# A change to a kernel

A Trainium2 kernel in raw Bass. Each change is traced through the code before it is run; then its result is given, and at the end why.

## The inputs

From the reference program:

~~~python
kernel_name = 'mk_vit_tower_d1_tok_img512_r4_0a3ec5'
~~~

The reference program's inputs, by name, type and shape:

~~~text
x: float32 [64, 3, 224, 224]
L0_tok_w: float32 [128, 768]
L0_tok_b: float32 [128]
L0_attn_Wq: float32 [512, 128]
L0_attn_Wkv: float32 [1024, 128]
L0_attn_Wo: float32 [128, 512]
L0_ffn_router_w: float32 [11, 128]
L0_ffn_W1: float32 [6, 128, 341]
L0_ffn_b1: float32 [6, 341]
L0_ffn_W2: float32 [6, 341, 128]
L0_ffn_b2: float32 [6, 128]
~~~

## The kernel

This version passes the check below. Parts that the changes do not touch are left out, as marked.

~~~python
import concourse.bass as bass
from concourse import mybir
from contextlib import ExitStack
P = 128
F32 = mybir.dt.float32
F32R = mybir.dt.float32r
U32 = mybir.dt.uint32
I32 = mybir.dt.int32
ALU = mybir.AluOpType
ACT = mybir.ActivationFunctionType
AX = mybir.AxisListType
IMAGES, CHANNELS, SIDE, PATCH = 64, 3, 224, 16
GRID = SIDE // PATCH
PLACES = GRID * GRID
D = 128
K_PATCH = CHANNELS * PATCH * PATCH
KT = K_PATCH // P
ROWS8 = P // PATCH
HEADS, DH = 8, 64
PAIRS = HEADS // 2
EXPERTS, FF, PARTS = 6, 341, 11
FT = -(-EXPERTS * FF // P)
FPAD = FT * P
FEW = EXPERTS // 2
FT_FEW = -(-FEW * FF // P)
EPS = 1e-5
MASKED = -1000000.0
TILES = PLACES * IMAGES // P
HALF_W = GRID // 2
CHUNKS = TILES // HALF_W
BODY = 2 * HALF_W
AHEAD = 3
PACK = AHEAD + 1
BEHIND = 2
START = BEHIND + 1
TURNS = (TILES - PACK - START) // BODY
HALVES = 2
SUMS = GRID - 1
IPAIRS = IMAGES // 2
PT = 2 * PLACES
HP = PLACES // 2
class Tile:
    def __init__(self, turn, k):
        self.turn, self.k = turn, k
    def plus(self, d):
        return Tile(self.turn, self.k + d)
    def count(self, per, extra):
        return self.turn * (per * BODY) + (per * self.k + extra)
    def looped(self):
        return not isinstance(self.turn, int)
    def real(self):
        return self.looped() or 0 <= self.k < TILES
def norms(n):
    first, second = n.plus(AHEAD).real(), n.plus(-1).real()
    return slice(0 if first else 1, 2 if second else 1)
def until(eng, sem, value):
    if not isinstance(value, int) or value > 0:
        eng.wait_ge(sem, value)
def steps(eng, step):
    for n in range(-PACK, START):
        step(Tile(0, n))
    with eng.Fori(0, TURNS) as turn:
        for n in range(START, START + BODY):
            step(Tile(turn, n))
    for n in range(START + TURNS * BODY, TILES + BEHIND):
        step(Tile(0, n))
class Pair:
    def __init__(self, turn, k):
        self.turn, self.k = turn, k
    def plus(self, d):
        return Pair(self.turn, self.k + d)
    def count(self, per, extra):
        return self.turn * (2 * per) + (per * self.k + extra)
    def number(self):
        return self.k if isinstance(self.turn, int) else None
    def first(self):
        return self.number() == 0
    def last(self):
        return self.number() == IPAIRS - 1
def pairs(eng, pair):
    for k in range(2):
        pair(Pair(0, k))
    with eng.Fori(0, (IPAIRS - 4) // 2) as turn:
        for k in range(2, 4):
            pair(Pair(turn, k))
    for k in range(IPAIRS - 2, IPAIRS):
        pair(Pair(0, k))
def build(nc, x, tok_w, tok_b, wq, wkv, wo, router_w, w1, b1, w2, b2, part_w, out):
    h1_dram = nc.dram_tensor("h1_dram", (IMAGES, PLACES, D), F32, kind="Internal").ap()
    ctx = ExitStack()
    with ctx:
        def sb(name, shape, dt=F32, at=ctx):
            return at.enter_context(nc.sbuf_tensor(name, shape, dt))
        def sem(name):
            return ctx.enter_context(nc.semaphore(name))
        z2T = sb("z2T", [P, IMAGES, PLACES])
        w1_raw = sb("w1_raw", [P, FPAD])
        w2_raw = sb("w2_raw", [P, FT, D])
        ident = sb("ident", [P, P])
        b1_rows = sb("b1_rows", [FT, P])
        b1_col = sb("b1_col", [P, FT])
        b2_sb = sb("b2_sb", [EXPERTS, D])
        router_sb = sb("router_sb", [PARTS, D])
        routerT = sb("routerT", [P, PARTS])
        part_sb = sb("part_sb", [PARTS, EXPERTS])
        eps = sb("eps", [P, 1])
        onehot = sb("onehot", [EXPERTS, FPAD])
# ... lines 108 to 115 left out
        wq_raw = sb("wq_raw", [P, PAIRS, D], at=one)
        wk_raw = sb("wk_raw", [P, PAIRS, D], at=one)
        wv_raw = sb("wv_raw", [P, PAIRS, D], at=one)
        wo_raw = sb("wo_raw", [P, HEADS * DH], at=one)
# ... lines 120 to 158 left out
        ew = sb("ew", [EXPERTS, IMAGES], at=two)
        ew_unit = sb("ew_unit", [P, FT, IMAGES], at=two)
        b2w = sb("b2w", [P, IMAGES], at=two)
        late_w = sb("late_w", [1, 2], at=two)
        late_used = sb("late_used", [1, 1], I32, at=two)
        ewp = sb("ewp", [P, 2, FT, 2], at=two)
# ... lines 165 to 174 left out
        bank = [ctx.enter_context(nc.psum_tensor(f"bank{i}", [P, 512], F32)) for i in range(8)]
        xT_ps = bank[0:2]
        wide = bank[2:4]
        s_ps, t_ps, y_ps, h_ps = bank[4:8]
        tw_in, bias_in, attn_w_in, mlp_w_in = sem("tw_in"), sem("bias_in"), sem("attn_w_in"), sem("mlp_w_in")
        x_in = [sem("x_in0"), sem("x_in1")]
        consts, zeroed, prep_pe, prep_ev, prep_hi = \
            sem("consts"), sem("zeroed"), sem("prep_pe"), sem("prep_ev"), sem("prep_hi")
        packed = sem("packed")
        xT_ready, xT_done = sem("xT_ready"), sem("xT_done")
        proj_ready, h0_done = sem("proj_ready"), sem("h0_done")
        stats_done = [sem("stats1_done"), sem("stats2_done")]
        moments_done, log_done, guess_done = sem("moments_done"), sem("log_done"), sem("guess_done")
        newton = sem("newton")
        z_ready, zT_ready, zT_done, zT_lo_done = \
            sem("z_ready"), sem("zT_ready"), sem("zT_done"), sem("zT_lo_done")
        kq_ready, kq_done = sem("kq_ready"), sem("kq_done")
        vw_ready, vw_done = sem("vw_ready"), sem("vw_done")
        s_ready, masked, max_done, shifted, exp_done, sum_done, inv_done, p_ready = \
            sem("s_ready"), sem("masked"), sem("max_done"), sem("shifted"), sem("exp_done"), \
            sem("sum_done"), sem("inv_done"), sem("p_ready")
        pT_ready, pT_done, pv_ready, h1_done = sem("pT_ready"), sem("pT_done"), sem("pv_ready"), sem("h1_done")
        h1_saved = [sem("h1_saved0"), sem("h1_saved1")]
        z2_ready, z2T_ready, z2T_done = sem("z2_ready"), sem("z2T_ready"), sem("z2T_done")
        route_vec, route_pe, route_act, route_pool = \
            sem("route_vec"), sem("route_pe"), sem("route_act"), sem("route_pool")
        w_hi_done, w_lo_done = sem("w_hi_done"), sem("w_lo_done")
        row_summed, second_gate = sem("row_summed"), sem("second_gate")
        zp_hi_done, zp_ready = sem("zp_hi_done"), sem("zp_ready")
        up_ready, gelu_done, gw_hi_done, gw_ready, down_done = \
            sem("up_ready"), sem("gelu_done"), sem("gw_hi_done"), sem("gw_ready"), sem("down_done")
        late_vec, late_known, ewp_ready = sem("late_vec"), sem("late_known"), sem("ewp_ready")
        yT_done, o_ready, o_done = sem("yT_done"), sem("o_ready"), sem("o_done")
        h1_loaded = [sem("h1_loaded0"), sem("h1_loaded1")]
        o_saved = [sem("o_saved0"), sem("o_saved1")]
        block = ctx.enter_context(nc.Block())
        def load_x(eng, r, half):
            for a in range(2):
                src = x[:, :, bass.ds((2 * r + a) * PATCH, PATCH), half * HALF_W * PATCH:(half + 1) * HALF_W * PATCH]
                src = src.rearrange("b c y w -> b c y w")
                for c in range(CHANNELS):
                    eng.dma_start(xbuf[a * IMAGES:(a + 1) * IMAGES, half, c * PATCH:(c + 1) * PATCH, :],
                                  src[:, c, :, :]).then_inc(x_in[half], 16)
        X_DMAS = 2 * CHANNELS * 16
        def by_use(eng, mlp):
            used = eng.value_load(late_used[0:1, 0:1], min_val=0, max_val=1)
            with eng.If(used < 1):
                mlp(FT_FEW)
            with eng.Else():
                mlp(FT)
        @block.sync
        def _(sp):
            load_x(sp, 0, 0)
            sp.wait_ge(attn_w_in, 4 * 16)
            load_x(sp, 0, 1)
            def save_h1(m):
                sp.wait_ge(h1_done, m.count(1, 1))
                r2 = m.k // GRID * 2
                w = m.k % GRID
                for a in range(2):
                    place = m.turn * (2 * GRID) + ((r2 + a) * GRID + w)
                    sp.dma_start(h1_dram[:, bass.ds(place, 1), :].rearrange("b o d -> b (o d)"),
                                 h1[a * IMAGES:(a + 1) * IMAGES, m.k % 2, :]).then_inc(h1_saved[m.k % 2], 16)
            def step(n):
                m = n.plus(AHEAD)
                if m.real() and m.k % HALF_W == HALF_W - 1 and (m.looped() or m.k + BODY < TILES):
                    sp.wait_ge(packed, m.count(2, 2))
                    load_x(sp, m.turn + (m.k // BODY + 1), m.k // HALF_W % 2)
                if n.plus(-1).real():
                    save_h1(n.plus(-1))
            steps(sp, step)
            for k in range(2):
                sp.wait_ge(h1_saved[k], 32 * TILES // 2)
            def load_h1(j):
                if j.number() not in (0, 1):
                    sp.wait_ge(o_done, j.count(1, -1))
                for b in range(2):
                    img = j.count(2, b)
                    sp.dma_start(h1_in[:, j.k % 2, 2 * b:2 * b + 2, :],
                                 h1_dram[bass.ds(img, 1), :, :].rearrange("o (p a) d -> (o p) a d", a=2)
                                 ).then_inc(h1_loaded[j.k % 2], 16)
            def save(j):
                sp.wait_ge(o_done, j.count(1, 1))
                for b in range(2):
                    img = j.count(2, b)
                    sp.dma_start(out[bass.ds(img, 1), :, :].rearrange("o (p a) d -> (o p) a d", a=2),
                                 o_sb[:, j.k % 2, 2 * b:2 * b + 2, :]).then_inc(o_saved[j.k % 2], 16)
            def pair(j):
                load_h1(j)
                if not j.first():
                    save(j.plus(-1))
                if j.last():
                    save(j)
            pairs(sp, pair)
            for k in range(2):
                sp.wait_ge(o_saved[k], 32 * IPAIRS // 2)
        @block.gpsimd
        def _(pool):
            pool.memset(ident[:, :], 0.0).then_inc(zeroed, 1)
            pool.memset(mask[:, :, :], 3.0e38).then_inc(zeroed, 1)
            pool.memset(eps[:, :], EPS).then_inc(consts, 1)
            pool.memset(b1_rows[:, :], 0.0).then_inc(zeroed, 1)
            pool.memset(w1_raw[:, EXPERTS * FF:FPAD], 0.0).then_inc(zeroed, 1)
            pool.memset(w2_raw[:, FT - 1, :], 0.0).then_inc(zeroed, 1)
            pool.wait_ge(zeroed, 5)
            pool.affine_select(out=ident[:, :], in_=ident[:, :], compare_op=ALU.not_equal, fill=1.0,
                               base=0, pattern=[[-1, P]], channel_multiplier=1).then_inc(consts, 1)
            for a in range(2):
                pool.wait_ge(consts, 2 + a)
                m = mask[a * IMAGES:(a + 1) * IMAGES, :, :]
                pool.affine_select(out=m, in_=m, compare_op=ALU.is_ge, fill=MASKED, base=0,
                                   pattern=[[0, HEADS], [-1, IMAGES]], channel_multiplier=1).then_inc(consts, 1)
            pool.wait_ge(consts, 4)
            pool.memset(onehot[:, :], 1.0).then_inc(route_pool, 1)
            pool.iota(places[:, :], pattern=[[1, PARTS]], base=0, channel_multiplier=0,
                      allow_small_or_imprecise_dtypes=True).then_inc(route_pool, 1)
            pool.wait_ge(route_pool, 2)
            pool.affine_select(out=onehot[:, :], in_=onehot[:, :], compare_op=ALU.is_ge, fill=0.0, base=0,
                               pattern=[[1, FPAD]], channel_multiplier=-FF).then_inc(route_pool, 1)
            pool.wait_ge(route_pool, 3)
            pool.affine_select(out=onehot[:, :], in_=onehot[:, :], compare_op=ALU.is_ge, fill=0.0, base=FF - 1,
                               pattern=[[-1, FPAD]], channel_multiplier=FF).then_inc(route_pool, 1)
            pool.memset(late_expert[:, :], 1.0).then_inc(route_pool, 1)
            pool.wait_ge(route_pool, 5)
            pool.affine_select(out=late_expert[:, :], in_=late_expert[:, :], compare_op=ALU.is_ge, fill=0.0,
                               base=-FEW, pattern=[[0, 1]], channel_multiplier=1).then_inc(route_pool, 1)
            def step(n):
                b = n.k % 2
                if n.real():
                    pool.wait_ge(max_done, n.count(1, 1))
                    pool.tensor_tensor(sm[:, b, :, :], sm[:, b, :, :],
                                       smax[:, b, :].unsqueeze(2).to_broadcast([P, HEADS, IMAGES]),
                                       ALU.subtract).then_inc(shifted, 1)
                if n.real():
                    pool.wait_ge(inv_done, n.count(1, 1))
                    pool.tensor_tensor(pe_[:, b, :, :], pe_[:, b, :, :],
                                       sinv[:, b, :].unsqueeze(2).to_broadcast([P, HEADS, IMAGES]),
                                       ALU.mult).then_inc(p_ready, 1)
            steps(pool, step)
# ... lines 314 to 316 left out
            pool.wait_ge(w_hi_done, 1)
            pool.tensor_tensor(w1_lo[:, :], w1_raw[:, :], w1_hi[:, :].bitcast(F32), ALU.subtract).then_inc(w_lo_done, 1)
            pool.wait_ge(w_hi_done, 2)
            pool.tensor_tensor(w2_lo[:, :, :], w2_raw[:, :, :], w2_hi[:, :, :].bitcast(F32), ALU.subtract).then_inc(w_lo_done, 1)
            def mlp(tiles):
                def weigh(j, t):
                    pool.wait_ge(gelu_done, j.count(tiles, t + 1))
                    if not (j.first() and t < 4):
                        pool.wait_ge(down_done, j.count(tiles, t - 3))
                    if t == 0:
                        pool.wait_ge(ewp_ready, j.count(1, 1))
                    pool.tensor_tensor(gw_hi[:, t % 4, :].rearrange("p (b s) -> p b s", b=2),
                                       g[:, t % 4, :].rearrange("p (b s) -> p b s", b=2),
                                       ewp[:, j.k % 2, t, :].unsqueeze(2).to_broadcast([P, 2, PLACES]),
                                       ALU.mult).then_inc(gw_hi_done, 1)
                def pair(j):
                    for t in range(tiles):
                        weigh(j, t)
                pairs(pool, pair)
            pool.wait_ge(late_known, 1)
            by_use(pool, mlp)
        @block.scalar
        def _(act):
            act.dma_start(tw_raw[:, :], tok_w).then_inc(tw_in, 16)
            act.dma_start(tok_bias[:, :], tok_b.partition_broadcast(P)).then_inc(bias_in, 16)
            for dst, src in ((wq_raw, wq), (wk_raw, wkv[0:HEADS * DH, :]), (wv_raw, wkv[HEADS * DH:2 * HEADS * DH, :])):
                act.dma_start(dst[:, :, :], src.rearrange("(t p) j -> p t j", p=P)).then_inc(attn_w_in, 16)
            act.dma_start(wo_raw[:, :], wo).then_inc(attn_w_in, 16)
            act.wait_ge(zeroed, 5)
            act.wait_ge(x_in[0], X_DMAS)
            full = (FT - 1) * P
            rest = EXPERTS * FF - full
            act.dma_start(w1_raw[:, 0:EXPERTS * FF].rearrange("p (e f) -> p e f", e=EXPERTS),
                          w1.rearrange("e d f -> d e f")).then_inc(mlp_w_in, 16)
            w2_rows = w2.rearrange("e f d -> (e f) d")
            act.dma_start(w2_raw[:, 0:FT - 1, :], w2_rows[0:full, :].rearrange("(t p) d -> p t d", p=P)).then_inc(mlp_w_in, 16)
            act.dma_start(w2_raw[0:rest, FT - 1, :], w2_rows[full:full + rest, :]).then_inc(mlp_w_in, 16)
            b1_flat = b1.rearrange("e f -> (e f)")
            act.dma_start(b1_rows[0:FT - 1, :], b1_flat[0:full].rearrange("(t p) -> t p", p=P)).then_inc(mlp_w_in, 16)
            act.dma_start(b1_rows[FT - 1:FT, 0:rest], b1_flat[full:full + rest].rearrange("(o p) -> o p", o=1)).then_inc(mlp_w_in, 16)
            act.dma_start(b2_sb[:, :], b2).then_inc(mlp_w_in, 16)
            act.dma_start(router_sb[:, :], router_w).then_inc(mlp_w_in, 16)
            act.dma_start(part_sb[:, :], part_w).then_inc(mlp_w_in, 16)
            nc.scalar.preload_act_table_set("natural_log_exp_and_others")
            for i in range(2):
                act.wait_ge(prep_pe, i + 1)
                act.activation(twT[:, 3 * i:3 * i + 3, :], bank[i][:, 0:3 * P].rearrange("p (k e) -> p k e", e=D),
                               ACT.Copy).then_inc(prep_ev, 1)
            for q in range(2):
                act.wait_ge(prep_pe, 4 + q)
                act.activation(qk_hi[:, q, :, :], bank[4 + q][:, :].rearrange("p (k e) -> p k e", e=D),
                               ACT.Copy, scale=DH ** -0.5).then_inc(prep_hi, 1)
            def guess_rstd(n):
                w = norms(n)
                act.wait_ge(moments_done, n.count(1, AHEAD + 1))
                act.activation(lnv[:, w, :], moments[:, w, 1:2], ACT.Ln, bias=eps[:, 0:1]).then_inc(log_done, 1)
                act.wait_ge(log_done, n.count(1, AHEAD + 1))
                act.activation(guess[:, w, :], lnv[:, w, :], ACT.Exp, scale=-0.5).then_inc(guess_done, 1)
            def take_x(m, h):
                act.wait_ge(xT_ready, m.count(2, h + 1))
                until(act, proj_ready, m.count(1, 0))
                act.activation(xT[:, h, :, :], xT_ps[h][:, 0:3 * P].rearrange("p (k t) -> p k t", t=P),
                               ACT.Copy).then_inc(xT_done, 1)
            def take_vw(n, a):
                act.wait_ge(vw_ready, n.count(2, a + 1))
                if a == 0:
                    until(act, pv_ready, n.count(1, -1))
                act.activation(vw[:, n.k % 2, a, :, :], wide[a][:, :].rearrange("p (t f) -> p t f", f=D),
                               ACT.Copy).then_inc(vw_done, 1)
            def take_kq(m, i):
                act.wait_ge(kq_ready, m.count(2, i + 1))
                if i == 0:
                    until(act, s_ready, m.count(1, 0))
                act.activation(kq[:, 2 * i:2 * i + 2, :, :],
                               wide[i % 2][:, :].rearrange("p (h a t) -> p h a t", a=2, t=P),
                               ACT.Copy).then_inc(kq_done, 1)
# ... lines 393 to 426 left out
            steps(act, step)
            act.wait_ge(mlp_w_in, 8 * 16)
            act.wait_ge(p_ready, TILES)
            act.wait_ge(h1_saved[0], 32 * TILES // 2)
            act.wait_ge(h1_saved[1], 32 * TILES // 2)
            act.activation(w1_hi[:, :], w1_raw[:, :], ACT.Copy).then_inc(w_hi_done, 1)
            act.activation(w2_hi[:, :, :], w2_raw[:, :, :], ACT.Copy).then_inc(w_hi_done, 1)
            act.wait_ge(route_vec, 3)
            act.activation(gate[:, 1, 0:PARTS], gate[:, 0, 0:PARTS], ACT.Exp, bias=gate[:, 2, 8:9]).then_inc(route_act, 1)
            def mlp(tiles):
                def gelu(j, t):
                    act.wait_ge(up_ready, j.count(tiles, t + 1))
                    if not (j.first() and t < 4):
                        act.wait_ge(gw_ready, j.count(tiles, t - 3))
                    act.activation(g[:, t % 4, :], bank[t % 4][:, 0:PT], ACT.Gelu,
                                   bias=b1_col[:, t:t + 1]).then_inc(gelu_done, 1)
                def split_z(j):
                    until(act, up_ready, j.count(tiles, -tiles))
                    act.activation(zp_hi[:, j.k % 2, :],
                                   z2T[:, bass.ds(j.count(2, 0), 2), :].rearrange("p b t -> p (b t)"),
                                   ACT.Copy).then_inc(zp_hi_done, 1)
                def take_y(j):
                    act.wait_ge(down_done, j.count(tiles, tiles))
                    if not j.first():
                        act.wait_ge(o_ready, j.count(1, 0))
                    for b in range(2):
                        act.activation(yT[:, j.k % 2, b * PLACES:(b + 1) * PLACES],
                                       bank[4 + j.k % 2][:, b * PLACES:(b + 1) * PLACES], ACT.Identity,
                                       bias=b2p[:, j.k % 2, b:b + 1]).then_inc(yT_done, 1)
                def pair(j):
                    for t in range(tiles):
                        gelu(j, t)
                        if t == 1 and not j.last():
                            split_z(j.plus(1))
                        if t == 3 and not j.first():
                            take_y(j.plus(-1))
                    if j.last():
                        take_y(j)
                pairs(act, pair)
            act.activation(zp_hi[:, 0, :], z2T[:, 0:2, :].rearrange("p b t -> p (b t)"), ACT.Copy).then_inc(zp_hi_done, 1)
            act.wait_ge(route_vec, 19)
            act.wait_ge(late_known, 1)
            act.wait_ge(prep_ev, 9)
            by_use(act, mlp)
        @block.tensor
        def _(pe):
            def mm3(o, a_hi, a_lo, b_hi, b_lo, start, stop):
                pe.matmul(o, a_hi, b_hi, start=start, stop=False)
                pe.matmul(o, a_lo, b_hi, start=False, stop=False)
                return pe.matmul(o, a_hi, b_lo, start=False, stop=stop)
            pe.wait_ge(consts, 4)
            pe.wait_ge(tw_in, 16)
            for i in range(2):
                for k in range(3):
                    mm = pe.transpose(bank[i][:, k * P:(k + 1) * P], tw_raw[:, (3 * i + k) * P:(3 * i + k + 1) * P], ident[:, :])
                mm.then_inc(prep_pe, 1)
            pe.wait_ge(attn_w_in, 4 * 16)
            for t in range(PAIRS):
                mm = pe.transpose(bank[2][:, t * P:(t + 1) * P], wo_raw[:, t * P:(t + 1) * P], ident[:, :])
            mm.then_inc(prep_pe, 1)
            for q in range(2):
                for t in range(PAIRS):
                    r = slice(q * DH, (q + 1) * DH)
                    mm = pe.matmul(bank[4 + q][:, t * P:(t + 1) * P], wk_raw[r, t, :], wq_raw[r, t, :], start=True, stop=True)
                mm.then_inc(prep_pe, 1)
            pe.wait_ge(prep_ev, 5)
            for q in range(2):
                for t in range(PAIRS):
                    r = slice(q * DH, (q + 1) * DH)
                    mm = pe.matmul(bank[6 + q][:, t * P:(t + 1) * P], wv_raw[r, t, :], woT[r, t, :], start=True, stop=True)
                mm.then_inc(prep_pe, 1)
            pe.wait_ge(prep_ev, 7)
            def turn_x(m, h):
                pe.wait_ge(packed, m.count(2, h + 1))
                until(pe, xT_done, m.count(2, h - 1))
                for k in range(3):
                    row = (3 * h + k) * ROWS8
                    mm = pe.transpose(xT_ps[h][:, k * P:(k + 1) * P],
                                      patch[:, m.k % 2, row:row + ROWS8, :].rearrange("p r c -> p (r c)"), ident[:, :])
                mm.then_inc(xT_ready, 1)
            def project(m, h):
                pe.wait_ge(xT_done, m.count(2, h + 1))
                if h == 0:
                    until(pe, h0_done, m.count(1, 0))
                    until(pe, z2T_done, m.count(2, -2 * 5))
                for k in range(h * KT // 2, (h + 1) * KT // 2):
                    mm = pe.matmul(h_ps[:, 0:D], xT[:, h, k % 3, :], twT[:, k, :], start=(k == 0), stop=(k == KT - 1))
                if h == 1:
                    mm.then_inc(proj_ready, 1)
            def turn_z(m):
                pe.wait_ge(z_ready, m.count(1, 1))
                until(pe, h1_done, m.count(1, -3))
                pe.transpose(y_ps[:, 0:P], z[:, m.k % 2, :], ident[:, :]).then_inc(zT_ready, 1)
            def keys(m, i):
# ... lines 521 to 527 left out
                for q in range(2):
                    mm = mm3(wide[i % 2][:, q * 2 * P:(q + 1) * 2 * P], qk_hi[:, q, i, :], qk_lo[:, q, i, :],
                             zT_hi[:, :, :].rearrange("p a t -> p (a t)"), zT_lo[:, :, :].rearrange("p a t -> p (a t)"),
                             True, True)
                mm.then_inc(kq_ready, 1)
            def values(n, a):
                if n.k % 2 == 0:
                    pe.wait_ge(kq_done, n.count(2, a + 3))
                else:
                    pe.wait_ge(vw_done, n.count(2, a - 1))
                lhs = zT[:, n.k % HALF_W, a * IMAGES:(a + 1) * IMAGES]
                for q in range(2):
                    mm = pe.matmul(wide[a][q * IMAGES:(q + 1) * IMAGES, :], lhs, vo[:, q, :, :], start=True, stop=True)
                mm.then_inc(vw_ready, 1)
            def scores(n):
                pe.wait_ge(kq_done, n.count(2, 4 - n.k % 2 * 2))
                until(pe, masked, n.count(1, 0))
                for a in range(2):
                    t = slice(a * IMAGES, (a + 1) * IMAGES)
                    mm = pe.matmul(s_ps[t, :], zT[:, n.k % HALF_W, t], kq[:, :, n.k % 2, t], start=True, stop=True)
                mm.then_inc(s_ready, 1)
            def turn_p(m):
                pe.wait_ge(p_ready, m.count(1, 1))
                until(pe, pT_done, m.count(1, 0))
                for t in range(PAIRS):
                    mm = pe.transpose(t_ps[:, t * P:(t + 1) * P], pe_[:, m.k % 2, 2 * t:2 * t + 2, :].rearrange("p h k -> p (h k)"), ident[:, :])
                mm.then_inc(pT_ready, 1)
            def mix(m, h):
                if h == 0:
# ... lines 557 to 565 left out
                if h == 1:
                    mm.then_inc(pv_ready, 1)
            def turn_z2(m):
                pe.wait_ge(z2_ready, m.count(1, 1))
                h0_seen = m.count(1, 6) if m.looped() else min(m.k + 6, TILES)
                pe.wait_ge(h0_done, h0_seen)
                pe.transpose(h_ps[:, 0:P], z2[:, m.k % 2, :], ident[:, :]).then_inc(z2T_ready, 1)
# ... lines 573 to 607 left out
            steps(pe, step)
            pe.wait_ge(mlp_w_in, 8 * 16)
            pe.wait_ge(vw_done, 2 * TILES)
            pe.transpose(bank[3][:, 0:FT], b1_rows[:, :], ident[0:FT, 0:FT])
            pe.transpose(bank[3][:, 64:64 + PARTS], router_sb[:, :], ident[0:PARTS, 0:PARTS]).then_inc(prep_pe, 1)
            pe.wait_ge(prep_ev, 9)
            pe.wait_ge(route_vec, 1)
            pe.wait_ge(z2T_done, 2 * TILES)
            pe.matmul(bank[6][0:IMAGES, 0:PARTS], zsum[:, :], routerT[:, :], start=True, stop=True).then_inc(route_pe, 1)
            pe.wait_ge(route_vec, 13)
            pe.transpose(bank[6][0:PARTS, 0:IMAGES], gate[:, 7, 0:PARTS], ident[0:IMAGES, 0:IMAGES]).then_inc(route_pe, 1)
            pe.wait_ge(route_vec, 14)
            pe.matmul(bank[6][0:EXPERTS, 0:IMAGES], part_sb[:, :], gateT[:, :], start=True, stop=True).then_inc(route_pe, 1)
            pe.wait_ge(route_vec, 16)
            pe.wait_ge(route_pool, 6)
            pe.matmul(bank[7][0:1, 0:IMAGES], late_expert[:, :], ew[:, :], start=True, stop=True).then_inc(route_pe, 1)
            for t in range(FT):
                mm = pe.matmul(bank[4 + t // 8][:, t % 8 * IMAGES:(t % 8 + 1) * IMAGES], onehot[:, t * P:(t + 1) * P],
                               ew[:, :], start=True, stop=True)
            pe.matmul(bank[6][:, 0:IMAGES], b2_sb[:, :], ew[:, :], start=True, stop=True).then_inc(route_pe, 1)
            pe.wait_ge(w_lo_done, 2)
            def mlp(tiles):
                def up(j, t):
                    if t == 0:
                        pe.wait_ge(zp_ready, j.count(1, 1))
                    if not (j.first() and t < 4):
                        pe.wait_ge(gelu_done, j.count(tiles, t - 3))
                    f = slice(t * P, (t + 1) * P)
                    mm3(bank[t % 4][:, 0:PT], w1_hi[:, f], w1_lo[:, f], zp_hi[:, j.k % 2, :], zp_lo[:, j.k % 2, :],
                        True, True).then_inc(up_ready, 1)
                def down(j, t):
                    pe.wait_ge(gw_ready, j.count(tiles, t + 1))
                    if t == 0 and j.number() not in (0, 1):
                        pe.wait_ge(yT_done, j.count(2, -2))
                    mm = mm3(bank[4 + j.k % 2][:, 0:PT], w2_hi[:, t, :], w2_lo[:, t, :], gw_hi[:, t % 4, :],
                             gw_lo[:, t % 4, :], t == 0, t == tiles - 1)
                    mm.then_inc(down_done, 1)
                    return mm
                def turn_y(j):
                    pe.wait_ge(yT_done, j.count(2, 2))
                    if not j.first():
                        pe.wait_ge(o_done, j.count(1, 0))
                    for b in range(2):
                        for a in range(2):
                            c = 2 * b + a
                            mm = pe.transpose(bank[6][0:HP, c * D:(c + 1) * D],
                                              yT[:, j.k % 2, b * PLACES + a:(b + 1) * PLACES:2], ident[:, :])
                    mm.then_inc(o_ready, 1)
                lead = 3
                for t in range(lead):
                    up(Pair(0, 0), t)
                def pair(j):
                    for t in range(tiles):
                        if t + lead < tiles:
                            up(j, t + lead)
                        elif not j.last():
                            up(j.plus(1), t + lead - tiles)
                        down(j, t)
                        if t == 5 and not j.first():
                            turn_y(j.plus(-1))
                    if j.last():
                        turn_y(j)
                pairs(pe, pair)
            pe.wait_ge(route_vec, 19)
            pe.wait_ge(late_known, 1)
            by_use(pe, mlp)
        @block.vector
        def _(dve):
            dve.wait_ge(prep_pe, 3)
            dve.tensor_copy(woT[:, :, :], bank[2][:, :].rearrange("p (t f) -> p t f", f=D)).then_inc(prep_ev, 1)
            for q in range(2):
                dve.wait_ge(prep_hi, 1 + q)
                dve.scalar_tensor_tensor(out=qk_lo[:, q, :, :], in0=bank[4 + q][:, :].rearrange("p (k e) -> p k e", e=D),
                                         scalar=DH ** -0.5, in1=qk_hi[:, q, :, :].bitcast(F32), op0=ALU.mult,
                                         op1=ALU.subtract).then_inc(prep_ev, 1)
            for q in range(2):
                dve.wait_ge(prep_pe, 6 + q)
# ... lines 685 to 687 left out
            def newton_step(n):
# ... lines 689 to 699 left out
                dve.wait_ge(newton, n.count(3, 3 * AHEAD + 3))
            def norm_apply(which, src, dst, done):
                dve.tensor_scalar(dst, src, moments[:, which, 0:1], rstd[:, which, 0:1], ALU.subtract, ALU.mult).then_inc(done, 1)
            def pack(m, h):
                c, w = m.k // HALF_W % 2, m.k % HALF_W
                rows = slice(h * CHANNELS * PATCH // 2, (h + 1) * CHANNELS * PATCH // 2)
                if h == 0:
                    if w == 0:
                        dve.wait_ge(x_in[c], m.turn * X_DMAS + X_DMAS * (m.k // BODY + 1))
                    until(dve, xT_ready, m.count(2, -2))
                dve.tensor_copy(patch[:, m.k % 2, rows, :], xbuf[:, c, rows, w * PATCH:(w + 1) * PATCH]).then_inc(packed, 1)
# ... lines 711 to 760 left out
            def sum_row(c):
                span = slice(c * GRID, PLACES if c == SUMS - 1 else (c + 1) * GRID)
                return dve.tensor_reduce(zpart[:, :, c], z2T[:, :, span], AX.X, ALU.add)
            def step_and_sum(n):
                step(n)
                c = n.k - START - TURNS * BODY
                if not n.looped() and 0 <= c < SUMS - 1:
                    dve.wait_ge(z2T_done, 2 * BODY * (c // 2 + 1))
                    sum_row(c).then_inc(row_summed, 1)
            steps(dve, step_and_sum)
            rv = [0]
            def link(ins):
                rv[0] += 1
                ins.then_inc(route_vec, 1)
            dve.wait_ge(prep_pe, 8)
            dve.tensor_copy(b1_col[:, :], bank[3][:, 0:FT]).then_inc(prep_ev, 1)
            dve.tensor_copy(routerT[:, :], bank[3][:, 64:64 + PARTS]).then_inc(prep_ev, 1)
            dve.wait_ge(z2T_done, 2 * TILES)
            dve.wait_ge(p_ready, TILES)
            dve.wait_ge(h1_saved[0], 32 * TILES // 2)
            dve.wait_ge(h1_saved[1], 32 * TILES // 2)
            sum_row(SUMS - 1).then_inc(row_summed, 1)
            dve.wait_ge(row_summed, SUMS)
            link(dve.tensor_reduce(zsum[:, :], zpart[:, :, :], AX.X, ALU.add))
            dve.wait_ge(route_pe, 1)
            link(dve.tensor_scalar(gate[:, 0, 0:PARTS], bank[6][0:IMAGES, 0:PARTS], 1.0 / PLACES, None, ALU.mult))
            dve.wait_ge(route_vec, 2)
            link(dve.tensor_reduce(gate[:, 2, 8:9], gate[:, 0, 0:PARTS], AX.X, ALU.max, negate=True))
            dve.wait_ge(route_act, 1)
            link(dve.tensor_reduce(gate[:, 2, 9:10], gate[:, 1, 0:PARTS], AX.X, ALU.add))
            dve.wait_ge(route_vec, 4)
            link(dve.reciprocal(gate[:, 2, 10:11], gate[:, 2, 9:10]))
            dve.wait_ge(route_vec, 5)
            link(dve.tensor_scalar(gate[:, 3, 0:PARTS], gate[:, 1, 0:PARTS], gate[:, 2, 10:11], None, ALU.mult))
            dve.wait_ge(route_vec, 6)
            link(dve.max(gate[:, 4, 0:8], gate[:, 3, 0:PARTS]))
            dve.wait_ge(route_vec, 7)
            link(dve.max_index(gate_idx[:, :], gate[:, 4, 0:8], gate[:, 3, 0:PARTS]))
            link(dve.tensor_tensor(gate[:, 2, 11:12], gate[:, 4, 0:1], gate[:, 4, 1:2], ALU.add))
            dve.wait_ge(route_vec, 9)
            link(dve.reciprocal(gate[:, 2, 12:13], gate[:, 2, 11:12]))
            link(dve.tensor_copy(gate[:, 2, 14:16], gate_idx[:, 0:2]))
            dve.wait_ge(route_vec, 11)
            dve.wait_ge(route_pool, 2)
            link(dve.tensor_scalar(gate[:, 5, 0:PARTS], places[:, :], gate[:, 2, 14:15], gate[:, 4, 0:1], ALU.is_equal, ALU.mult))
            dve.tensor_scalar(gate[:, 6, 0:PARTS], places[:, :], gate[:, 2, 15:16], gate[:, 4, 1:2],
                              ALU.is_equal, ALU.mult).then_inc(second_gate, 1)
            dve.wait_ge(route_vec, 12)
            dve.wait_ge(second_gate, 1)
            dve.tensor_tensor(gate[:, 7, 0:PARTS], gate[:, 5, 0:PARTS], gate[:, 6, 0:PARTS], ALU.add).then_inc(second_gate, 1)
            dve.wait_ge(second_gate, 2)
            link(dve.tensor_scalar(gate[:, 7, 0:PARTS], gate[:, 7, 0:PARTS], gate[:, 2, 12:13], None, ALU.mult))
            dve.wait_ge(route_pe, 2)
            link(dve.tensor_copy(gateT[:, :], bank[6][0:PARTS, 0:IMAGES]))
            dve.wait_ge(route_pe, 3)
            link(dve.tensor_copy(ew_raw[:, :], bank[6][0:EXPERTS, 0:IMAGES]))
            dve.wait_ge(route_vec, 15)
            link(dve.scalar_tensor_tensor(out=ew[:, :], in0=ew_raw[:, :], scalar=1e-6, in1=ew_raw[:, :],
                                          op0=ALU.is_gt, op1=ALU.mult))
            dve.wait_ge(route_pe, 4)
            dve.tensor_reduce(late_w[:, 0:1], bank[7][0:1, 0:IMAGES], AX.X, ALU.add).then_inc(late_vec, 1)
            dve.wait_ge(late_vec, 1)
            dve.tensor_scalar(late_used[:, :], late_w[:, 0:1], 0.0, None, ALU.is_gt).then_inc(late_known, 1)
            dve.wait_ge(route_pe, 5)
            for i in range(2):
                link(dve.tensor_copy(ew_unit[:, 8 * i:8 * i + 8, :],
                                     bank[4 + i][:, :].rearrange("p (t b) -> p t b", b=IMAGES)))
            link(dve.tensor_copy(b2w[:, :], bank[6][:, 0:IMAGES]))
            dve.wait_ge(route_vec, 19)
            def weights_of(j):
                img = j.count(2, 0)
                dve.tensor_copy(b2p[:, j.k % 2, :], b2w[:, bass.ds(img, 2)])
                dve.tensor_copy(ewp[:, j.k % 2, :, :], ew_unit[:, :, bass.ds(img, 2)]).then_inc(ewp_ready, 1)
            def split_z(j):
                b = j.k % 2
                src = z2T[:, bass.ds(j.count(2, 0), 2), :].rearrange("p b t -> p (b t)")
                dve.wait_ge(zp_hi_done, j.count(1, 1))
                dve.tensor_tensor(zp_lo[:, b, :], src, zp_hi[:, b, :].bitcast(F32), ALU.subtract).then_inc(zp_ready, 1)
            def add_h1(j):
                dve.wait_ge(o_ready, j.count(1, 1))
                k = j.k // 2
                dve.wait_ge(h1_loaded[j.k % 2], j.turn * 32 + 32 * (k + 1))
                until(dve, o_saved[j.k % 2], j.turn * 32 + 32 * k)
                dve.tensor_tensor(o_sb[:, j.k % 2, :, :], bank[6][0:HP, :].rearrange("p (c d) -> p c d", d=D),
                                  h1_in[:, j.k % 2, :, :], ALU.add).then_inc(o_done, 1)
            def mlp(tiles):
                def weigh(j, t):
                    dve.wait_ge(gw_hi_done, j.count(tiles, t + 1))
                    if not (j.first() and t < 4):
                        dve.wait_ge(down_done, j.count(tiles, t - 3))
                    if t == 0:
                        dve.wait_ge(ewp_ready, j.count(1, 1))
                    for b in range(2):
                        s = slice(b * PLACES, (b + 1) * PLACES)
                        lo = dve.scalar_tensor_tensor(out=gw_lo[:, t % 4, s], in0=g[:, t % 4, s],
                                                      scalar=ewp[:, j.k % 2, t, b:b + 1],
                                                      in1=gw_hi[:, t % 4, s].bitcast(F32), op0=ALU.mult,
                                                      op1=ALU.subtract)
                    lo.then_inc(gw_ready, 1)
                def pair(j):
                    for t in range(tiles):
                        weigh(j, t)
                        if t == 2 and not j.last():
                            split_z(j.plus(1))
                        if t == 4 and not j.last():
                            weights_of(j.plus(1))
                        if t == 6 and not j.first():
                            add_h1(j.plus(-1))
                    if j.last():
                        add_h1(j)
                pairs(dve, pair)
            split_z(Pair(0, 0))
            weights_of(Pair(0, 0))
            by_use(dve, mlp)
_INS = ['x', 'L0_tok_w', 'L0_tok_b', 'L0_attn_Wq', 'L0_attn_Wkv', 'L0_attn_Wo', 'L0_ffn_router_w', 'L0_ffn_W1',
        'L0_ffn_b1', 'L0_ffn_W2', 'L0_ffn_b2']
_PARTITIONS = [(6,), (5, 1), (4, 2), (4, 1, 1), (3, 3), (3, 2, 1), (3, 1, 1, 1), (2, 2, 2), (2, 2, 1, 1),
               (2, 1, 1, 1, 1), (1, 1, 1, 1, 1, 1)]
def kernel(**inputs):
    import numpy as _np
    import concourse.bacc as _bacc
    from concourse import mybir as _mybir
    from concourse.bass_utils import run_bass_kernel_spmd as _run
    nc = _bacc.Bacc("TRN2", target_bir_lowering=False, num_devices=1)
    arrays, args = {}, []
    for name in _INS:
        a = _np.ascontiguousarray(inputs[name])
        arrays[f"in_{name}"] = a
        args.append(nc.dram_tensor(f"in_{name}", a.shape, _mybir.dt.from_np(a.dtype), kind="ExternalInput").ap())
    table = _np.zeros((PARTS, EXPERTS), dtype=_np.float32)
    for i, parts in enumerate(_PARTITIONS):
        for e, n in enumerate(parts):
            table[i, e] = n / 6
    arrays["in_part_w"] = table
    args.append(nc.dram_tensor("in_part_w", table.shape, F32, kind="ExternalInput").ap())
    out = nc.dram_tensor("out_0", (IMAGES, PLACES, D), F32, kind="ExternalOutput").ap()
# ... lines 897 to 900 left out
~~~

## The check

Each version is built for the chip and then run in the instruction-level simulator with its race detector on. The run must end, and the outputs must be finite and agree with the reference within bounds. A version can fail by a data race, a semaphore race, a deadlock, NaN or inf, wrong values, a read of memory that it has not written, or a refusal by the build. The simulator fills memory that was never written with NaN and refuses most reads of bytes that still belong to an earlier tile.

## Change 1, to the kernel above

~~~diff
--- before.py
+++ after.py
@@ -199,7 +199,7 @@
         route_vec, route_pe, route_act, route_pool = \
             sem("route_vec"), sem("route_pe"), sem("route_act"), sem("route_pool")
         w_hi_done, w_lo_done = sem("w_hi_done"), sem("w_lo_done")
-        row_summed, second_gate = sem("row_summed"), sem("second_gate")
+        row_summed, second_gate, unit_weights_done = sem("row_summed"), sem("second_gate"), sem("unit_weights_done")
         zp_hi_done, zp_ready = sem("zp_hi_done"), sem("zp_ready")
         up_ready, gelu_done, gw_hi_done, gw_ready, down_done = \
             sem("up_ready"), sem("gelu_done"), sem("gw_hi_done"), sem("gw_ready"), sem("down_done")
@@ -217,6 +217,7 @@
                                   src[:, c, :, :]).then_inc(x_in[half], 16)
         X_DMAS = 2 * CHANNELS * 16
         def by_use(eng, mlp):
+            eng.wait_ge(late_known, 1)
             used = eng.value_load(late_used[0:1, 0:1], min_val=0, max_val=1)
             with eng.If(used < 1):
                 mlp(FT_FEW)
@@ -224,9 +225,25 @@
                 mlp(FT)
         @block.sync
         def _(sp):
+            for dst, src in ((wq_raw, wq), (wk_raw, wkv[0:HEADS * DH, :]), (wv_raw, wkv[HEADS * DH:2 * HEADS * DH, :])):
+                sp.dma_start(dst[:, :, :], src.rearrange("(t p) j -> p t j", p=P)).then_inc(attn_w_in, 16)
+            sp.dma_start(wo_raw[:, :], wo).then_inc(attn_w_in, 16)
             load_x(sp, 0, 0)
-            sp.wait_ge(attn_w_in, 4 * 16)
             load_x(sp, 0, 1)
+            sp.wait_ge(zeroed, 5)
+            full = (FT - 1) * P
+            rest = EXPERTS * FF - full
+            sp.dma_start(w1_raw[:, 0:EXPERTS * FF].rearrange("p (e f) -> p e f", e=EXPERTS),
+                          w1.rearrange("e d f -> d e f")).then_inc(mlp_w_in, 16)
+            w2_rows = w2.rearrange("e f d -> (e f) d")
+            sp.dma_start(w2_raw[:, 0:FT - 1, :], w2_rows[0:full, :].rearrange("(t p) d -> p t d", p=P)).then_inc(mlp_w_in, 16)
+            sp.dma_start(w2_raw[0:rest, FT - 1, :], w2_rows[full:full + rest, :]).then_inc(mlp_w_in, 16)
+            b1_flat = b1.rearrange("e f -> (e f)")
+            sp.dma_start(b1_rows[0:FT - 1, :], b1_flat[0:full].rearrange("(t p) -> t p", p=P)).then_inc(mlp_w_in, 16)
+            sp.dma_start(b1_rows[FT - 1:FT, 0:rest], b1_flat[full:full + rest].rearrange("(o p) -> o p", o=1)).then_inc(mlp_w_in, 16)
+            sp.dma_start(b2_sb[:, :], b2).then_inc(mlp_w_in, 16)
+            sp.dma_start(router_sb[:, :], router_w).then_inc(mlp_w_in, 16)
+            sp.dma_start(part_sb[:, :], part_w).then_inc(mlp_w_in, 16)
             def save_h1(m):
                 sp.wait_ge(h1_done, m.count(1, 1))
                 r2 = m.k // GRID * 2
@@ -333,30 +350,11 @@
                     for t in range(tiles):
                         weigh(j, t)
                 pairs(pool, pair)
-            pool.wait_ge(late_known, 1)
             by_use(pool, mlp)
         @block.scalar
         def _(act):
             act.dma_start(tw_raw[:, :], tok_w).then_inc(tw_in, 16)
             act.dma_start(tok_bias[:, :], tok_b.partition_broadcast(P)).then_inc(bias_in, 16)
-            for dst, src in ((wq_raw, wq), (wk_raw, wkv[0:HEADS * DH, :]), (wv_raw, wkv[HEADS * DH:2 * HEADS * DH, :])):
-                act.dma_start(dst[:, :, :], src.rearrange("(t p) j -> p t j", p=P)).then_inc(attn_w_in, 16)
-            act.dma_start(wo_raw[:, :], wo).then_inc(attn_w_in, 16)
-            act.wait_ge(zeroed, 5)
-            act.wait_ge(x_in[0], X_DMAS)
-            full = (FT - 1) * P
-            rest = EXPERTS * FF - full
-            act.dma_start(w1_raw[:, 0:EXPERTS * FF].rearrange("p (e f) -> p e f", e=EXPERTS),
-                          w1.rearrange("e d f -> d e f")).then_inc(mlp_w_in, 16)
-            w2_rows = w2.rearrange("e f d -> (e f) d")
-            act.dma_start(w2_raw[:, 0:FT - 1, :], w2_rows[0:full, :].rearrange("(t p) d -> p t d", p=P)).then_inc(mlp_w_in, 16)
-            act.dma_start(w2_raw[0:rest, FT - 1, :], w2_rows[full:full + rest, :]).then_inc(mlp_w_in, 16)
-            b1_flat = b1.rearrange("e f -> (e f)")
-            act.dma_start(b1_rows[0:FT - 1, :], b1_flat[0:full].rearrange("(t p) -> t p", p=P)).then_inc(mlp_w_in, 16)
-            act.dma_start(b1_rows[FT - 1:FT, 0:rest], b1_flat[full:full + rest].rearrange("(o p) -> o p", o=1)).then_inc(mlp_w_in, 16)
-            act.dma_start(b2_sb[:, :], b2).then_inc(mlp_w_in, 16)
-            act.dma_start(router_sb[:, :], router_w).then_inc(mlp_w_in, 16)
-            act.dma_start(part_sb[:, :], part_w).then_inc(mlp_w_in, 16)
             nc.scalar.preload_act_table_set("natural_log_exp_and_others")
             for i in range(2):
                 act.wait_ge(prep_pe, i + 1)
@@ -464,8 +462,6 @@
                         take_y(j)
                 pairs(act, pair)
             act.activation(zp_hi[:, 0, :], z2T[:, 0:2, :].rearrange("p b t -> p (b t)"), ACT.Copy).then_inc(zp_hi_done, 1)
-            act.wait_ge(route_vec, 19)
-            act.wait_ge(late_known, 1)
             act.wait_ge(prep_ev, 9)
             by_use(act, mlp)
         @block.tensor
@@ -621,11 +617,6 @@
             pe.wait_ge(route_vec, 16)
             pe.wait_ge(route_pool, 6)
             pe.matmul(bank[7][0:1, 0:IMAGES], late_expert[:, :], ew[:, :], start=True, stop=True).then_inc(route_pe, 1)
-            for t in range(FT):
-                mm = pe.matmul(bank[4 + t // 8][:, t % 8 * IMAGES:(t % 8 + 1) * IMAGES], onehot[:, t * P:(t + 1) * P],
-                               ew[:, :], start=True, stop=True)
-            pe.matmul(bank[6][:, 0:IMAGES], b2_sb[:, :], ew[:, :], start=True, stop=True).then_inc(route_pe, 1)
-            pe.wait_ge(w_lo_done, 2)
             def mlp(tiles):
                 def up(j, t):
                     if t == 0:
@@ -656,6 +647,11 @@
                 lead = 3
                 for t in range(lead):
                     up(Pair(0, 0), t)
+                for t in range(tiles):
+                    mm = pe.matmul(bank[4 + t // 8][:, t % 8 * IMAGES:(t % 8 + 1) * IMAGES],
+                                   onehot[:, t * P:(t + 1) * P], ew[:, :], start=True, stop=True)
+                pe.matmul(bank[6][:, 0:IMAGES], b2_sb[:, :], ew[:, :], start=True, stop=True).then_inc(route_pe, 1)
+                pe.wait_ge(w_lo_done, 2)
                 def pair(j):
                     for t in range(tiles):
                         if t + lead < tiles:
@@ -668,8 +664,7 @@
                     if j.last():
                         turn_y(j)
                 pairs(pe, pair)
-            pe.wait_ge(route_vec, 19)
-            pe.wait_ge(late_known, 1)
+            pe.wait_ge(w_lo_done, 1)
             by_use(pe, mlp)
         @block.vector
         def _(dve):
@@ -821,12 +816,6 @@
             dve.tensor_reduce(late_w[:, 0:1], bank[7][0:1, 0:IMAGES], AX.X, ALU.add).then_inc(late_vec, 1)
             dve.wait_ge(late_vec, 1)
             dve.tensor_scalar(late_used[:, :], late_w[:, 0:1], 0.0, None, ALU.is_gt).then_inc(late_known, 1)
-            dve.wait_ge(route_pe, 5)
-            for i in range(2):
-                link(dve.tensor_copy(ew_unit[:, 8 * i:8 * i + 8, :],
-                                     bank[4 + i][:, :].rearrange("p (t b) -> p t b", b=IMAGES)))
-            link(dve.tensor_copy(b2w[:, :], bank[6][:, 0:IMAGES]))
-            dve.wait_ge(route_vec, 19)
             def weights_of(j):
                 img = j.count(2, 0)
                 dve.tensor_copy(b2p[:, j.k % 2, :], b2w[:, bass.ds(img, 2)])
@@ -868,9 +857,16 @@
                             add_h1(j.plus(-1))
                     if j.last():
                         add_h1(j)
+                split_z(Pair(0, 0))
+                dve.wait_ge(route_pe, 5)
+                dve.tensor_copy(b2w[:, :], bank[6][:, 0:IMAGES])
+                for i in range(tiles // 8):
+                    ws = dve.tensor_copy(ew_unit[:, 8 * i:8 * i + 8, :],
+                                         bank[4 + i][:, :].rearrange("p (t b) -> p t b", b=IMAGES))
+                ws.then_inc(unit_weights_done, 1)
+                dve.wait_ge(unit_weights_done, 1)
+                weights_of(Pair(0, 0))
                 pairs(dve, pair)
-            split_z(Pair(0, 0))
-            weights_of(Pair(0, 0))
             by_use(dve, mlp)
 _INS = ['x', 'L0_tok_w', 'L0_tok_b', 'L0_attn_Wq', 'L0_attn_Wkv', 'L0_attn_Wo', 'L0_ffn_router_w', 'L0_ffn_W1',
         'L0_ffn_b1', 'L0_ffn_W2', 'L0_ffn_b2']
~~~

### Trace

1. The diff, in order.
 - New semaphore `unit_weights_done`.
 - `by_use` gains `eng.wait_ge(late_known, 1)` before `value_load`.
 - SP takes over the `attn_w_in` and `mlp_w_in` loads. Its `attn_w_in` wait goes, and `zeroed, 5` moves to SP.
 - Pool loses its separate `late_known` wait.
 - ACT loses the loads, the `zeroed` and `x_in[0]` waits, and the `route_vec, 19` and `late_known` waits.
 - PE: the `onehot` matmuls (banks 4 and 5) and the `b2_sb` matmul (bank 6) move into `mlp` after three `up` calls and run over `range(tiles)`. The `w_lo_done, 2` wait moves behind them, and `w_lo_done, 1` stands before `by_use`.
 - DVE: the copies into `ew_unit` and `b2w` move into `mlp`, with `range(tiles // 8)`. `split_z(Pair(0,0))` and `weights_of(Pair(0,0))` move with them.

2. Constants. 6*341 = 2046, so `FT` = 16 and `FPAD` = 2048. 3*341 = 1023, so `FT_FEW` = 8. `by_use` emits `mlp(8)` when `used < 1`, else `mlp(16)`.

3. SP loads. Can a memset of the zero tail land on loaded weights? `w1_raw` is zeroed in columns 2046..2047 and loaded in 0..2045. `w2_raw[:, 15, :]` and `b1_rows` are zeroed whole and then partly loaded. `sp.wait_ge(zeroed, 5)` precedes those DMAs, and the five `zeroed` increments are ident, mask, b1_rows, w1 tail and w2 tail. The intermediate count is never waited on. Closed.

4. Load counts. Four DMAs give `attn_w_in` = 64, which PE awaits as `4 * 16`. Eight DMAs give `mlp_w_in` = 128, which ACT and PE await as `8 * 16`. Each wait asks for the full total, so the Trainium skill's warning about partial counts with several DMAs in flight ("DMA: Bandwidth & Descriptors") does not bite. `load_x(sp, 0, 0)` and `load_x(sp, 0, 1)` write different halves of `xbuf` on different semaphores.

5. Does ACT still have an order behind Pool's `eps` memset after losing `zeroed, 5`? `eps` increments `consts`. PE waits `consts, 4`, whose four increments include that one. ACT waits `prep_pe, 1` before its first activation, and PE increments it only after the `consts` wait. `guess_rstd` comes later. The chain covers `eps`. The removed `x_in[0]` wait guarded no ACT read among the printed lines.

6. `late_used`. DVE writes it with `.then_inc(late_known, 1)`, and all four engines that call `by_use` now wait for 1 before `value_load`, DVE included. DVE previously leaned on `route_vec, 19`; the new wait replaces it.

7. PE, early `up`. `up(Pair(0,0), 0)` reads `w1_hi`, `w1_lo`, `zp_hi[:,0]` and `zp_lo[:,0]`. Pool raises `w_lo_done` to 1 on the `w1_lo` subtraction, itself after `w_hi_done, 1`. `zp_ready, 1` comes from DVE `split_z`, after `zp_hi_done, 1`. Banks 0..2 are written; PE has passed `vw_done, 2 * TILES` for the wide banks. The `w2_lo` read in `down` comes after `pe.wait_ge(w_lo_done, 2)`. Ordered.

8. Is there a cycle? DVE enters `mlp`, runs `split_z`, then waits `route_pe, 5`. PE waits `zp_ready, 1`, does `up` 0, 1 and 2 (no `gelu_done` wait, as `j.first() and t < 4`), then the weight matmuls, with `b2_sb` giving `route_pe` = 5. ACT raises `zp_hi_done` before its `by_use`. Pool finishes both `w_lo_done` increments before its `by_use`. No cycle.

9. Banks. The `b2_sb` matmul writes bank 6 after PE passed `route_vec, 16`, which follows DVE's bank 6 read into `ew_raw` (15). Bank 7 is read by DVE before PE writes other banks in `mlp`. `down(Pair 0)` writes bank 4 only after `gw_ready`, which needs `ewp_ready`, which follows DVE's copies out of banks 4 and 5. Bank 6 is next written by `turn_y`, later still. The matmuls within a bank use disjoint columns with `start=True` and never accumulate further, so cleared bits cost nothing.

10. DVE's `b2w` copy has no increment of its own, and `weights_of` reads `b2w`. The Trainium skill says in "PSUM — Partial Sum Buffer" that the VectorE queue is strict FIFO and that engine-attached updates fire on completion. The last `ew_unit` copy, issued after `b2w`, carries `unit_weights_done`, and DVE waits for 1. Only one branch runs, so the value 1 is reached once. Does this order the same-engine read? The order rests on completion of the later FIFO instruction; closed.

11. Bytes of `ew_unit`, tiles = 16: `range(2)` writes slots 0:8 from bank 4 and 8:16 from bank 5. PE filled t = 0..15, 8 per bank, 8*64 = 512 columns each. All 16 slots are written.

12. Bytes of `ew_unit`, tiles = 8: PE fills bank 4 with t = 0..7. DVE runs `range(1)` and writes only `ew_unit[:, 0:8, :]`. Then `weights_of` executes `dve.tensor_copy(ewp[:, j.k % 2, :, :], ew_unit[:, :, bass.ds(img, 2)])`. The middle index is unsliced, so 16 slots are read: 8..15 have no writer in this branch. Before, two copies wrote all of them outside the branch. Does any other printed line write `ew_unit`? None does; it is allocated `at=two`, and its old copies were deleted. The first trip reads images 0 and 1 of slots 8..15, the middle trips images `2j` and `2j+1`, the last 62 and 63.

13. Does that value matter? `weigh` in both engines takes `ewp[..., t, ...]` with t < 8, so the outputs would stay right. The read itself is still of bytes that were never written as `ew_unit`: either NaN fill or leftovers of a tensor in the `one` scope.

14. Is the branch taken? `late_used` is 1 if any image puts weight on experts 3..5. Only four of the eleven partition rows have four or more parts (3111, 2211, 21111, 111111). Whether all 64 images keep their top two among the other seven depends on the inputs, which the printed lines do not fix. A short path of half the tiles, with this change trimming more work from it, makes it plausible that the checked inputs take it. If `mlp(16)` runs, step 11 shows a clean version.

15. Weighing. Orders, counts and banks all close. One fault stands: in the `FT_FEW` branch the first `weights_of(Pair(0, 0))` reads eight unwritten slots of `ew_unit`, on every schedule, before any pair begins on DVE. The forecast is a read of unwritten memory, with a pass left if the inputs use the late experts.

Verdict before the run: it reads memory that it has not written, or goes out of bounds (chance of passing: 27 in 100).

### Result

The version read memory that it had not written, or went out of bounds.

~~~text
RuntimeError: Attempt to read data for sbuf tensor ew_unit (id: 67) accessed memory that's potentially conflicting with
  - xbuf (line 93, 
~~~

## Trying a fix

Step 12 found this fault. The message's `ew_unit` is the source read in `weights_of`, and `xbuf`, named at line 93, likely holds the bytes under slots 8..15 that `mlp(8)` never writes. The message is cut there. `b2w` has no tile slots.

~~~diff
--- before.py
+++ after.py
@@ -817,8 +817,8 @@
             dve.wait_ge(late_vec, 1)
             dve.tensor_scalar(late_used[:, :], late_w[:, 0:1], 0.0, None, ALU.is_gt).then_inc(late_known, 1)
-            def weights_of(j):
+            def weights_of(j, tiles):
                 img = j.count(2, 0)
                 dve.tensor_copy(b2p[:, j.k % 2, :], b2w[:, bass.ds(img, 2)])
-                dve.tensor_copy(ewp[:, j.k % 2, :, :], ew_unit[:, :, bass.ds(img, 2)]).then_inc(ewp_ready, 1)
+                dve.tensor_copy(ewp[:, j.k % 2, 0:tiles, :], ew_unit[:, 0:tiles, bass.ds(img, 2)]).then_inc(ewp_ready, 1)
             def split_z(j):
                 b = j.k % 2
@@ -853,5 +853,5 @@
                             split_z(j.plus(1))
                         if t == 4 and not j.last():
-                            weights_of(j.plus(1))
+                            weights_of(j.plus(1), tiles)
                         if t == 6 and not j.first():
                             add_h1(j.plus(-1))
@@ -866,5 +866,5 @@
                 ws.then_inc(unit_weights_done, 1)
                 dve.wait_ge(unit_weights_done, 1)
-                weights_of(Pair(0, 0))
+                weights_of(Pair(0, 0), tiles)
                 pairs(dve, pair)
             by_use(dve, mlp)
~~~

Each branch now reads exactly the slots that its own copies wrote: 0..7 for `mlp(8)` and 0..15 for `mlp(16)`. Both `weigh` functions use only `t < tiles`, so nothing reads the unfilled part of `ewp`. Semaphore counts and tensor sizes stay the same. What remains is a second fault behind this one, such as the early `up` calls or a removed wait having left a race; the orders recounted in the trace make that unlikely. Chance of passing: 86 in 100.

The patched version passed the check.

The run confirms that the narrowed reads pass, and that none of the orders change 1 moved fails in the branch taken. The patch cures the fault and gives up none of the change. With `tiles` = 16 the new slices cover the whole axis, so the patch changes only `mlp(8)`; that it turned the failure into a pass shows that the checked inputs took `mlp(8)`. The pass therefore says nothing of `mlp(16)`, and the patched version was not run on a chip. The call in `pair` was not tested apart from the first call.

## Why change 1 failed

The deciding rule is the check's: the simulator refuses most reads of bytes that still belong to an earlier tensor, whether or not the values are used afterwards. Before the change, `for i in range(2)` stood outside the branch and wrote all 16 slots, and `dve.wait_ge(route_vec, 19)` held `weights_of` until those copies were done. On a chip the stale values would only be copied into `ewp` slots 8..15, while both `weigh` functions use `t` below `tiles` = 8. By the code the output is unharmed; not run.

The trace in hindsight. The forecast was right, and step 12 decided it. The message bears on the doubt in step 14: a run with `mlp(16)` would have written all slots, so the checked inputs took the short branch. It also bears on step 13's choice between NaN fill and leftovers: it names `xbuf`, so the read was refused over bytes that still belonged to an earlier tensor. The line that allocates `xbuf` is left out, so its overlap with slots 8..15 rests on the message. Step 14's count holds: of the eleven rows, (3,1,1,1), (2,2,1,1), (2,1,1,1,1) and (1,1,1,1,1,1) have four or more parts. Its branch choice was a guess about the inputs. The pass of the patched version bears out steps 7 to 9 for the branch that ran.

To carry over. When a write is narrowed to a count that depends on the branch, check that every reader of that buffer in that branch, including whole-axis slices such as `[:, :, ...]`, reads only what some earlier write has filled, even if the extra elements are never used afterwards. Either narrow the read by the same count or let another write fill the rest.
